# A change to a kernel

A Trainium2 kernel in raw Bass. Each change is traced through the code before it is run; then its result is given, and at the end why.

## The inputs

From the reference program:

~~~python
kernel_name = 'mk_adaln_d1_jaxref_r8_6d5e88'
~~~

The reference program's inputs, by name, type and shape:

~~~text
L0_attn_x: float32 [32, 256, 128]
L0_attn_Wq1: float32 [128, 128]
L0_attn_bq1: float32 [128]
L0_attn_Wk1: float32 [128, 128]
L0_attn_bk1: float32 [128]
L0_attn_Wk2: float32 [128, 128]
L0_attn_bk2: float32 [128]
L0_attn_Wproj: float32 [128, 128]
L0_attn_bproj: float32 [128]
L0_ffn_centroids: float32 [8, 128]
L0_ffn_ln_g: float32 [8, 128]
L0_ffn_ln_b: float32 [8, 128]
L0_ffn_W1: float32 [8, 128, 512]
L0_ffn_b1: float32 [8, 512]
L0_ffn_W2: float32 [8, 512, 128]
L0_ffn_b2: float32 [8, 128]
L0_c: float32 [32, 128]
L0_wmod: float32 [128, 768]
~~~

## The kernel

This version passes the check below. Parts that the changes do not touch are left out, as marked.

~~~python
from contextlib import ExitStack
import numpy as np
import concourse.bass as bass
from concourse import mybir
P = 128
F32 = mybir.dt.float32
BF16 = mybir.dt.bfloat16
I32 = mybir.dt.int32
ALU = mybir.AluOpType
ACT = mybir.ActivationFunctionType
AX = mybir.AxisListType
LN_EPS = 1e-5
CUM_EPS = 1e-6
MA_SLOPE = 0.02
MA_K = 0.02
LN_SCALE = 2.0 ** -44
LN_SHIFT = -44 * 0.6931471805599453
def build_block(nc, x, Wq1, bq1, Wk1, bk1, Wk2, bk2, Wproj, bproj, centroids, ln_g, ln_b,
                W1, b1, W2, b2, cond, wmod, out):
    B, L, D = x.shape
    E, _, F = W1.shape
    T = B * L
    NT = T // P
    CS = 2
    CT = CS * L
    CN = CT // P
    NC = T // CT
    GT = 2 * CN
    LP = L + 1
    FT = 2 * P
    FS = FT // P
    NJ = T // FT + E - 1
# ... lines 33 to 38 stand in the diff
    assert D == P and NC % 2 == 0 and B == 32
    xt = x.rearrange("b l d -> (b l) d").rearrange("(t p) d -> p t d", p=P)
    ot = out.rearrange("b l d -> (b l) d").rearrange("(t p) d -> p t d", p=P)
    W1f = W1.rearrange("e d f -> (e d) f")
    W2f = W2.rearrange("e f d -> (e f) d")
    rows_dram = nc.dram_tensor("expert_rows", ((E + 1) * RS, W), F32, kind="Internal").ap()
# ... lines 45 to 47 left out
    with ExitStack() as ctx:
        def sb(name, shape, dt=F32):
            return ctx.enter_context(nc.sbuf_tensor(name, shape, dt))
        def sem(name):
            return ctx.enter_context(nc.semaphore(name))
        ctx.enter_context(nc.allow_non_contiguous_dma(reason="biases are loaded as columns"))
        ctx.enter_context(nc.allow_low_precision(reason="numbers of slots are whole and below 2^24"))
        bank = [ctx.enter_context(nc.psum_tensor(f"bank{i}", [P, 512], F32)) for i in range(8)]
        ps_x, ps_q, ps_k, ps_k2, ps_proj, ps_z, ps_h, ps_gate = bank
        ident = sb("ident", [P, P])
# ... lines 58 to 68 left out
        neg_half = sb("neg_half", [P, CN])
# ... lines 70 to 72 left out
        wT = sb("wT", [P, 4, P])
        bias_raw = sb("bias_raw", [P, 3])
        bias = sb("bias", [P, 3])
        cent_raw = sb("cent_raw", [E, D])
        centT = sb("centT", [P, E])
        cond_sb = sb("cond_sb", [B, D])
# ... lines 79 to 81 left out
        wmod_sb = sb("wmod_sb", [P, 6 * D])
# ... lines 83 to 88 left out
        shared = sb("shared", [P, max(2 * B * D, NJ * FS * W)])
        wg = shared[:, 0:B * D].rearrange("p (b d) -> p b d", b=B)
        gbp_row = shared[0:1, B * D:2 * B * D].rearrange("p (b d) -> p b d", b=B)
# ... lines 92 to 97 stand in the diff
        x1_sb = sb("x1_sb", [P, 2, CN, D])
        work = sb("work", [P, 13 * 2 * CS * LP])
# ... lines 100 to 105 left out
        xh = sb("xh", [P, 2, CN, D])
        hT = carve([2, CS, LP])
        Kp = carve([2, CS, LP])
        KVp = carve([2, CS, LP])
        tq = carve([2, CS, LP])
        t2 = carve([2, CS, LP])
# ... lines 112 to 118 left out
        Mp = carve([2, CS, LP])
        Ot = sb("Ot", [P, 2, CS, L])
        zz = sb("zz", [P, 2, CN, D])
# ... lines 122 to 131 stand in the diff
        pick_c = sb("pick_c", [P, GT])
        onehot = sb("onehot", [P, GT, E], BF16)
# ... lines 134 to 137 left out
        slots = sb("slots", [P, GT], I32)
# ... lines 139 to 146 left out
        past = sb("past", [P, NJ, E])
        tile_e = sb("tile_e", [P, NJ])
        tile_ec = sb("tile_ec", [P, NJ])
# ... lines 150 to 156 stand in the diff
        mail = sb("mail", [1, 2, 2], I32)
        w1_sb = carve([2, F])
        w2_sb = carve([2, FC, D])
# ... lines 160 to 165 left out
        hid = carve([2, FC, FT])
        yT = carve([2, FT])
        u_sb = carve([2, FS, D])
# ... lines 169 to 175 stand in the diff
        s_const = sem("constants"); s_ident = sem("ident_ready"); s_iota = sem("iota_ready")
        s_pads = sem("pads_ready"); s_zero = sem("leading_columns")
# ... lines 178 to 186 stand in the diff
        s_SR = sem("SR_ready"); s_Oar = sem("Oar_ready"); s_E = sem("E_ready"); s_KE = sem("KE_ready")
        s_S2 = sem("S2_ready"); s_M = sem("M_ready"); s_O = sem("O_ready")
        s_proj = sem("proj_psum"); s_x1 = sem("x1_ready")
        s_zT = sem("zT_psum"); s_h2T = sem("h2T_ready"); s_h2 = sem("h2_psum"); s_row = sem("rows_ready")
        s_gates = sem("logits_psum"); s_oh = sem("onehot_steps"); s_ohr = sem("onehot_ready")
        s_rank = sem("rank_psum"); s_run = sem("run_steps"); s_slot = sem("slots_ready")
        s_scat = [sem(f"rows_scattered{i}") for i in range(2)]
        s_plan = sem("plan_steps"); s_planned = sem("plan_ready"); s_sel = sem("params_psum")
        s_par = sem("params_ready"); s_count = sem("counts_ready"); s_pad_out = sem("pads_out")
        s_mail = sem("mail_ready"); s_read = sem("mail_read")
        s_rin = [sem(f"rows_in{i}") for i in range(2)]
        s_win = [sem(f"expert_in{i}") for i in range(2)]
# ... lines 199 to 202 left out
        b_y = sem("b_y_psum"); b_yT = sem("b_yT_ready"); b_up = sem("b_u_psum"); b_u = sem("b_u_ready")
# ... lines 204 to 208 left out
        def alone(eng):
            eng.sem_inc(s_met[eng], 1)
        def wait(eng, s, value):
            if isinstance(value, int) and value <= 0:
                return
            eng.wait_ge(s, value)
        class At:
            def __init__(self, c, half, par):
                self.c, self.half, self.par = c, half, par
                self.fixed = isinstance(c, int)
            def __add__(self, o):
                k = self.par + o
                return At(self.c + o, self.half + k // 2, k % 2)
            def within(self, n):
                return not self.fixed or 0 <= self.c < n
        def walk(eng, first, lo, hi, last, body):
# ... lines 225 to 244 stand in the diff
            sp.dma_start(wg[:, :, :].rearrange("p b d -> p (b d)"),
                         gates_dram[0].rearrange("b d -> (b d)").partition_broadcast(P)).then_inc(s_gin, 16)
            sp.dma_start(gbp_row[:, :, :].rearrange("o b d -> o (b d)"),
# ... lines 248 to 266 stand in the diff
                    alone(sp)
                    wait(sp, s_x1out[o.par], 16 * o.half)
# ... lines 269 to 275 stand in the diff
            sp.dma_start(rows_dram[E * RS:E * RS + FT, :].rearrange("(s p) w -> p s w", p=P),
                         pad_rows[:, :, :]).then_inc(s_pad_out, 16)
            sp.wait_ge(s_count, 1)
            for e in range(E):
                end = sp.value_load(end_i[0:1, e:e + 1], min_val=e * RS, max_val=e * RS + T)
                sp.dma_start(rows_dram[bass.ds(end, FT), :].rearrange("(s p) w -> p s w", p=P),
                             pad_rows[:, :, :]).then_inc(s_pad_out, 16)
# ... lines 283 to 300 stand in the diff
            ut = u_dram.rearrange("(t p) d -> p t d", p=P)
# ... lines 302 to 307 left out
        def _(pool):
# ... lines 309 to 312 left out
            pool.memset(neg_half[:, :], -0.5).then_inc(s_const, 1)
            pool.memset(ones_row[:, :], 1.0).then_inc(s_const, 1)
            pool.memset(ones_bf[:, :], 1.0).then_inc(s_const, 1)
            pool.memset(lower[:, :], 1.0).then_inc(s_const, 1)
# ... lines 317 to 337 stand in the diff
                                 token_no[:, bass.ds(c * CN, CN)].unsqueeze(2)).then_inc(s_tok, 1)
                wait(pool, s_tok, c + 1)
# ... lines 340 to 380 stand in the diff
            pool.iota(part_i[:, :], pattern=[[0, 1]], base=0, channel_multiplier=1).then_inc(s_iota, 1)
            pool.memset(pad_rows[:, :, :], 0.0).then_inc(s_pads, 1)
            pool.wait_ge(s_pads, 1)
            pool.memset(pad_rows[:, :, D:W].bitcast(I32), T).then_inc(s_pads, 1)
# ... lines 385 to 387 left out
            pool.tensor_copy(tile_no[:, :], iota_j[:, :]).then_inc(s_iota, 1)
            pool.tensor_copy(part_no[:, :], part_i[:, :]).then_inc(s_iota, 1)
            pool.memset(run_mask[:, :].rearrange("p (e t) -> p e t", e=E)[:, :, 0:1], 0.0).then_inc(s_iota, 1)
            for e in range(E):
# ... lines 392 to 401 stand in the diff
                    alone(pool)
                    pool.tensor_copy(mail[0:1, m.par, :],
                                     plan[0:1, bass.ds(m.c, 1), :].rearrange("p o w -> p (o w)")
                                     ).then_inc(s_mail, 1)
# ... lines 406 to 430 left out
        def _(pe):
            pe.wait_ge(s_ident, 2)
            pe.wait_ge(s_w, 64)
# ... lines 434 to 439 stand in the diff
            pe.wait_ge(s_mod_in, 16)
            for n, part in enumerate((0, 1, 3, 4)):
                mm = pe.matmul(ps_k2[:, n * B:(n + 1) * B], wmod_sb[:, part * D:(part + 1) * D], condT[:, :],
                               start=True, stop=True)
            mm.then_inc(s_setup_pe, 1)
            for n, part in enumerate((2, 5)):
                mm = pe.matmul(ps_proj[0:B, n * D:(n + 1) * D], condT[:, :], wmod_sb[:, part * D:(part + 1) * D],
# ... lines 447 to 451 left out
            def ranks(g):
                wait(pe, s_ohr, g + 1)
                oh = onehot[:, :, :].rearrange("p t e -> p e t")
                pe.matmul(ps_gate[:, GT * E:2 * GT * E].rearrange("p (e t) -> p e t", e=E), lower[:, :], oh,
                          start=True, stop=True)
# ... lines 457 to 473 stand in the diff
                        s = t * P // L
                        seq = o.c * CS + s
                        dst = ps_proj[:, t * P:(t + 1) * P]
                        pe.matmul(dst, Ot[:, o.par, s, (t * P) % L:(t * P) % L + P],
                                  wg[:, bass.ds(seq, 1), :].rearrange("p o d -> p (o d)"), start=True, stop=False)
                        mm = pe.matmul(dst, ones_row[:, :],
# ... lines 480 to 494 stand in the diff
                    wait(pe, s_h2T, 2 * z.c)
# ... lines 496 to 510 stand in the diff
                        mm = pe.transpose(ps_h[:, t * P:(t + 1) * P], h2T[:, k, t * P:(t + 1) * P], ident[:, :])
                    mm.then_inc(s_h2, 1)
                    if k == 0:
                        wait(pe, s_slot, z.half)
                    for t in range(CN):
                        at = (k * CN + t) * E
                        mm = pe.matmul(ps_gate[:, at:at + E], h2T[:, k, t * P:(t + 1) * P], centT[:, :],
                                       start=True, stop=True)
# ... lines 519 to 525 stand in the diff
            mm.then_inc(s_sel, 1)
            for s in (s_x1, s_row, s_K, s_tq, s_t2):
                pe.wait_ge(s, NC)
            pe.wait_ge(s_h2T, 2 * NC)
            def expert_tile(j):
# ... lines 531 to 559 left out
                if j.within(NJ):
                    k = j.par
                    for f in range(FC):
# ... lines 563 to 566 left out
                        mm = pe.matmul((ps_q, ps_k)[k][:, 0:FT], w2_sb[:, k, f, :], hid[:, k, f, :],
                                       start=(f == 0), stop=(f == FC - 1))
                    mm.then_inc(b_y, 1)
# ... lines 570 to 592 stand in the diff
            act.wait_ge(s_setup_act, 6)
            def chunk(c):
                n = c + 1
                if n.within(NC):
                    if n.fixed and n.c == 0:
                        act.wait_ge(s_modw, 4)
                    wait(act, s_xT, n.c + 1)
                    wait(act, s_O, n.c - 1)
                    for s in range(CS):
# ... lines 602 to 617 stand in the diff
                    wait(act, s_gates, z.c - 1)
                    for s in range(CS):
# ... lines 620 to 637 stand in the diff
                                   ACT.Copy).then_inc(s_row, 1)
            walk(act, *A_SPAN, chunk)
            act.wait_ge(s_sel, 1)
            act.activation(par[:, :, :], ps_x[:, 0:NV * NJ].rearrange("p (v j) -> p v j", v=NV),
                           ACT.Copy).then_inc(s_par, 1)
# ... lines 643 to 659 stand in the diff
                    wait(act, b_y, j.c - 1)
                    for f in range(2):
                        a = act.activation(hid[:, k, f, :], ps_proj[:, f * FT:(f + 1) * FT], ACT.Relu,
                                           bias=column(3 + f, j.c))
# ... lines 664 to 682 left out
        def _(dve):
            dve.memset(seq_mask[:, :], 1.0).then_inc(s_zero, 1)
            for k, (buf, v) in enumerate(((Kp, CUM_EPS), (KVp, 0.0))):
                dve.memset(buf[:, :, :, 0:1], v).then_inc(s_zero, 1)
            dve.memset(Ep[:, :, :, 0:2], 0.0).then_inc(s_zero, 1)
            dve.memset(Mp[:, :, :, 1:2], 0.0).then_inc(s_zero, 1)
# ... lines 689 to 706 stand in the diff
                dve.tensor_reduce(top[:, :], lg, AX.X, ALU.max).then_inc(s_oh, 1)
# ... lines 708 to 720 left out
            def slots_of(g):
                n = GT * E
                wait(dve, s_rank, g + 1)
                dve.tensor_copy(run_in[:, :, 0:1], run_out[:, :, GT:GT + 1]).then_inc(s_run, 1)
                dve.tensor_copy(run_in[:, :, 1:GT + 1],
                                ps_gate[:, 2 * n:3 * n].rearrange("p (e t) -> p e t", e=E)).then_inc(s_run, 1)
                wait(dve, s_run, 5 * g + 2)
                dve.tensor_tensor_scan(run_out[:, :, :].rearrange("p e t -> p (e t)"), run_mask[:, :],
                                       run_in[:, :, :].rearrange("p e t -> p (e t)"), 0.0, ALU.mult,
                                       ALU.add).then_inc(s_run, 1)
                wait(dve, s_run, 5 * g + 3)
                dve.tensor_tensor(slot_f[:, :, :], ps_gate[:, n:2 * n].rearrange("p (e t) -> p e t", e=E),
                                  run_out[:, :, 0:GT], ALU.add).then_inc(s_run, 1)
                wait(dve, s_run, 5 * g + 4)
                dve.tensor_tensor(slot_m[:, :, :], slot_f[:, :, :], onehot[:, :, :].rearrange("p t e -> p e t"),
                                  ALU.mult).then_inc(s_run, 1)
                wait(dve, s_run, 5 * g + 5)
                for k in range(2):
                    wait(dve, s_scat[k], 16 * CN * g)
                dve.tensor_reduce(slots[:, :], slot_m[:, :, :].rearrange("p e t -> p t e"), AX.X,
                                  ALU.add).then_inc(s_slot, 1)
            def chunk(c):
                here = c.within(NC)
                k = c.par
                if here:
                    if c.fixed and c.c == 0:
                        dve.wait_ge(s_zero, 6)
                    wait(dve, s_K, c.c + 1)
# ... lines 749 to 764 stand in the diff
                    wait(dve, s_xr[o.par], 16 * (o.half + 1))
                    wait(dve, s_x1out[o.par], 16 * o.half)
# ... lines 767 to 788 stand in the diff
                    wait(dve, s_M, c.c + 1)
# ... lines 790 to 806 stand in the diff
                                  ALU.add).then_inc(s_modw, 1)
# ... lines 808 to 817 left out
            dve.wait_ge(s_gabs, 1)
# ... lines 819 to 832 stand in the diff
                step[0] += 1
                ins.then_inc(s_plan, 1)
                dve.wait_ge(s_plan, step[0])
# ... lines 836 to 852 left out
            then(dve.tensor_tensor(is_e[:, :, :], is_e[:, :, :],
                                   shift[:, :].unsqueeze(1).to_broadcast([P, NJ, E + 1]), ALU.mult))
# ... lines 855 to 862 stand in the diff
                    k = j.par
                    wait(dve, b_l1[1], j.c + 1)
                    wait(dve, b_y, j.c - 1)
# ... lines 866 to 934 left out
~~~

## The check

Each version is built for the chip and then run in the instruction-level simulator with its race detector on. The run must end, and the outputs must be finite and agree with the reference within bounds. A version can fail by a data race, a semaphore race, a deadlock, NaN or inf, wrong values, a read of memory that it has not written, or a refusal by the build. The simulator fills memory that was never written with NaN and refuses most reads of bytes that still belong to an earlier tile. The race detector takes semaphore waits and drains, with what follows from them, as order. Queue order serves between TensorE's matmuls and transposes, except in the row-tile case below; on another engine it does not order a compute instruction's write after an earlier compute instruction's read, whatever the distance. It also counts as data races, when nothing orders them, two engines on one PSUM bank and 32-partition quadrant, reads included; two matmuls from different row tiles of one tiling mode into one bank and quadrant; and two Pool instructions in which different Q7 cores both read or both write the same 16 partitions, the cores being counted from each operand's start partition. A wait on an engine's compute instruction covers its earlier compute instructions. Most reads of SBUF or PSUM bytes last written under another tensor's name are refused, padding included.

## Change 1, to the kernel above

~~~diff
--- before.py
+++ after.py
@@ -33,6 +33,7 @@
     FC = F // P
     RS = T + FT
     W = D + 1
+    AHEAD = 3
     NV = 3 + FC
     ISQ = float(D) ** -0.5
     KAPPA = MA_SLOPE * ISQ
@@ -92,6 +93,7 @@
         rows_all = shared[:, 0:NJ * FS * W].rearrange("p (j s w) -> p j s w", j=NJ, s=FS)
         gb_bc = sb("gb_bc", [P, B, D])
         lnbias = sb("lnbias", [P, 1])
+        epsv = sb("epsv", [P, 1])
         params = sb("params", [E, NV * D])
         x_in = sb("x_in", [P, 2, CN, D])
         x_res = sb("x_res", [P, 2, CN, D])
@@ -122,10 +124,10 @@
         h2T = sb("h2T", [P, 2, CT])
         rows = sb("rows", [P, 2, CN, W])
         bn = [sb(f"bn{i}", [P, 2, CN, 6]) for i in range(2)]
-        mv = [sb(f"mv{i}", [P, 2, CN, 2]) for i in range(2)]
-        veps = [sb(f"veps{i}", [P, 2, CN]) for i in range(2)]
-        rstd = [sb(f"rstd{i}", [P, 2, CN]) for i in range(2)]
-        negm = [sb(f"negm{i}", [P, 2, CN]) for i in range(2)]
+        mv = sb("mv", [P, 2, 2, CN, 2])
+        lnv = sb("lnv", [P, 2, 2, CN])
+        rstd = sb("rstd", [P, 2, 2, CN])
+        negm = sb("negm", [P, 2, CN])
         top = sb("top", [P, GT])
         is_top = sb("is_top", [P, GT, E])
         pick = sb("pick", [P, GT])
@@ -150,7 +152,7 @@
         is_e = sb("is_e", [P, NJ, E + 1])
         row_f = sb("row_f", [P, NJ])
         row_g = sb("row_g", [P, NJ])
-        plan = sb("plan", [P, NJ, 2], I32)
+        plan = sb("plan", [P, NJ + AHEAD, 2], I32)
         sel = sb("sel", [E, NJ])
         par = sb("par", [P, NV, NJ])
         used[0] = 0
@@ -169,7 +171,7 @@
         ids = sb("ids", [P, 2, FS], I32)
         uc = carve([4, GT, D])
         x1c = sb("x1c", [P, 4, GT, D])
-        s_w = sem("weights_in"); s_small = sem("small_in"); s_mod_in = sem("mod_in")
+        s_w = sem("weights_in"); s_small = sem("small_in"); s_cond = sem("cond_in"); s_mod_in = sem("mod_in")
         s_x = [sem(f"x_in{i}") for i in range(2)]
         s_xr = [sem(f"x_res{i}") for i in range(2)]
         s_x1out = [sem(f"x1_out{i}") for i in range(2)]
@@ -178,9 +180,9 @@
         s_setup_pe = sem("setup_pe"); s_setup_act = sem("setup_act"); s_modw = sem("mod_ready"); s_lnb = sem("ln_shift_ready")
         s_th = sem("cond_tanh"); s_silu = sem("cond_silu"); s_gate = sem("gate_steps"); s_gabs = sem("gate_abs"); s_ise = sem("is_expert"); s_tok = sem("token_numbers")
         s_gout = sem("gates_out"); s_gin = sem("gates_in"); s_gbin = sem("gb_in"); s_wg = sem("wg_ready")
-        names = ("bn aggr veps rstd negm norm").split()
-        sA = {n: sem("x_" + n) for n in names}
-        sB = {n: sem("z_" + n) for n in names}
+        sA = {n: sem("x_" + n) for n in ("bn", "aggr", "norm")}
+        sB = {n: sem("z_" + n) for n in ("bn", "aggr", "norm")}
+        s_lnv = sem("ln_var_ready"); s_rstd = sem("rstd_ready"); s_negm = sem("neg_mean_ready")
         s_xT = sem("xT_psum"); s_hT = sem("hT_ready"); s_qkv = sem("qkv_psum")
         s_tq = sem("tq_ready"); s_t2 = sem("t2_ready"); s_K = sem("K_ready"); s_KV = sem("KV_ready")
         s_Kc = sem("Kc_ready"); s_Sc = sem("Sc_ready"); s_ln = sem("lnK_ready"); s_R = sem("R_ready")
@@ -225,20 +227,21 @@
             for c in range(first, lo):
                 body(At(c, c // 2, c % 2))
             with eng.Fori(lo // 2, hi // 2) as i:
-                body(At(i * 2, i, 0))
-                body(At(i * 2 + 1, i, 1))
+                at = At(i * 2 + lo % 2, i, lo % 2)
+                body(at)
+                body(at + 1)
             for c in range(hi, last):
                 body(At(c, c // 2, c % 2))
-        A_SPAN = (-2, 6, 14, NC + 4)
-        B_SPAN = (-3, 4, 36, NJ + 2)
+        A_SPAN = (-3, 7, 13, NC + 5)
+        B_SPAN = (-4, 4, 36, NJ + 1)
         s_met = {eng: sem(f"met_{n}") for n, eng in (("pool", nc.gpsimd), ("dve", nc.vector), ("sp", nc.sync))}
         block = ctx.enter_context(nc.Block())
         @block.sync
         def _(sp):
+            for k in range(2):
+                sp.dma_start(x_in[:, k, :, :], xt[:, k * CN:(k + 1) * CN, :]).then_inc(s_x[k], 16)
             for n, w in enumerate((Wq1, Wk1, Wk2, Wproj)):
                 sp.dma_start(w_raw[:, n, :], w).then_inc(s_w, 16)
-            for k in range(2):
-                sp.dma_start(x_in[:, k, :, :], xt[:, k * CN:(k + 1) * CN, :]).then_inc(s_x[k], 16)
             sp.wait_ge(s_gate, 6)
             sp.dma_start(gates_dram.rearrange("g b d -> b g d"), gates[:, :, :]).then_inc(s_gout, 16)
             sp.wait_ge(s_gout, 16)
@@ -248,19 +251,20 @@
                          gates_dram[2].rearrange("b d -> (b d)").partition_broadcast(1)).then_inc(s_gin, 16)
             x1t = x1_dram.rearrange("(t p) d -> p t d", p=P)
             def stream(c):
-                m = c + 2
-                if m.within(NC) and not (m.fixed and m.c < 2):
+                m = c + 4
+                if m.within(NC):
                     wait(sp, sA["norm"], CN * (m.c - 1))
                     alone(sp)
                     wait(sp, s_x[m.par], 16 * m.half)
                     alone(sp)
                     sp.dma_start(x_in[:, m.par, :, :], xt[:, bass.ds(m.c * CN, CN), :]).then_inc(s_x[m.par], 16)
-                if c.within(NC):
-                    wait(sp, s_x1, c.c - 1)
+                n = c + 1
+                if n.within(NC):
+                    wait(sp, s_x1, n.c - 1)
                     alone(sp)
-                    wait(sp, s_xr[c.par], 16 * c.half)
+                    wait(sp, s_xr[n.par], 16 * n.half)
                     alone(sp)
-                    sp.dma_start(x_res[:, c.par, :, :], xt[:, bass.ds(c.c * CN, CN), :]).then_inc(s_xr[c.par], 16)
+                    sp.dma_start(x_res[:, n.par, :, :], xt[:, bass.ds(n.c * CN, CN), :]).then_inc(s_xr[n.par], 16)
                 o = c + (-1)
                 if o.within(NC):
                     wait(sp, s_x1, o.c + 1)
@@ -269,7 +273,7 @@
                     alone(sp)
                     sp.dma_start(x1t[:, bass.ds(o.c * CN, CN), :], x1_sb[:, o.par, :, :]
                                  ).then_inc(s_x1out[o.par], 16)
-            walk(sp, 0, 4, 14, NC + 1, stream)
+            walk(sp, -2, 4, 12, NC + 1, stream)
             sp.dma_start(gb_bc[:, :, :].rearrange("p b d -> p (b d)"),
                          gates_dram[1].rearrange("b d -> (b d)").partition_broadcast(P)).then_inc(s_gbin, 16)
             sp.wait_ge(s_pads, 2)
@@ -283,18 +287,27 @@
             sp.wait_ge(s_pad_out, 16 * (E + 1))
             for k in range(2):
                 sp.wait_ge(s_scat[k], 16 * NT // 2)
-            def load_tile(j):
-                sp.wait_ge(s_mail, j.c + 1)
+            def load_tile(m):
+                sp.wait_ge(s_mail, m.c + 1)
                 alone(sp)
-                r = sp.value_load(mail[0:1, j.par, 1:2], min_val=0, max_val=E * RS)
+                e = sp.value_load(mail[0:1, m.par, 0:1], min_val=0, max_val=E - 1)
+                r = sp.value_load(mail[0:1, m.par, 1:2], min_val=0, max_val=E * RS)
                 sp.sem_inc(s_read, 1)
-                alone(sp)
-                wait(sp, s_rin[j.par], 16 * j.half)
-                alone(sp)
-                sp.dma_start(rows_all[:, bass.ds(j.c, 1), :, :].rearrange("p j s w -> p (j s) w"),
-                             rows_dram[bass.ds(r, FT), :].rearrange("(s p) w -> p s w", p=P)
-                             ).then_inc(s_rin[j.par], 16)
-            walk(sp, 0, 2, 38, NJ, load_tile)
+                if m.within(NJ):
+                    wait(sp, s_rin[m.par], 16 * m.half)
+                    alone(sp)
+                    sp.dma_start(rows_all[:, bass.ds(m.c, 1), :, :].rearrange("p j s w -> p (j s) w"),
+                                 rows_dram[bass.ds(r, FT), :].rearrange("(s p) w -> p s w", p=P)
+                                 ).then_inc(s_rin[m.par], 16)
+                j = m + (-AHEAD)
+                if j.within(NJ):
+                    wait(sp, b_y, j.c - 1)
+                    alone(sp)
+                    sp.dma_start(w1_sb[:, j.par, :], W1f[bass.ds(e * D, D), :]).then_inc(s_win[j.par], 16)
+                    sp.dma_start(w2_sb[:, j.par, :, :],
+                                 W2f[bass.ds(e * F, F), :].rearrange("(k p) d -> p k d", p=P)
+                                 ).then_inc(s_win[j.par], 16)
+            walk(sp, 0, 6, 38, NJ + AHEAD, load_tile)
             for k in range(2):
                 sp.wait_ge(s_uout[k], 16 * FS * ((NJ + 1 - k) // 2))
                 sp.wait_ge(s_x1out[k], 16 * NC // 2)
@@ -317,21 +330,7 @@
             pool.wait_ge(s_const, 4)
             pool.affine_select(out=lower[:, :], in_=lower[:, :], compare_op=ALU.is_gt, fill=0.0,
                                base=0, pattern=[[1, P]], channel_multiplier=-1).then_inc(s_const, 1)
-            def rsqrt_steps(at, s, mv_t, veps_t, rstd_t, negm_t, src, dst):
-                k = at.par
-                wait(pool, s["aggr"], CN * (at.c + 1))
-                alone(pool)
-                pool.tensor_scalar(veps_t[:, k, :], mv_t[:, k, :, 1], LN_EPS, None, ALU.add).then_inc(s["veps"], 1)
-                pool.tensor_scalar(negm_t[:, k, :], mv_t[:, k, :, 0], -1.0, None, ALU.mult).then_inc(s["negm"], 1)
-                wait(pool, s["veps"], at.c + 1)
-                pool.tensor_tensor(rstd_t[:, k, :], veps_t[:, k, :], neg_half[:, :], ALU.pow).then_inc(s["rstd"], 1)
-                wait(pool, s["negm"], at.c + 1)
-                wait(pool, s["rstd"], at.c + 1)
-                alone(pool)
-                for t in range(CN):
-                    pool.tensor_scalar(dst[:, k, t, :], src(t), negm_t[:, k, t:t + 1], rstd_t[:, k, t:t + 1],
-                                       ALU.add, ALU.mult).then_inc(s["norm"], 1)
-            def scatter(c, g, first):
+            def number_rows(c, g, first):
                 wait(pool, s_scat[first], 16 * CN * g)
                 alone(pool)
                 pool.tensor_copy(rows[:, first, :, D:W].bitcast(I32),
@@ -340,41 +339,49 @@
                 wait(pool, s_row, c + 1)
                 wait(pool, s_slot, g + 1)
                 alone(pool)
-                for t in range(CN):
+            def send(c, tiles):
+                for t in tiles:
                     pool.indirect_dma_start(rows_dram, bass.IndirectOffsetOnAxis(
-                        ap=slots[:, first * CN + t:first * CN + t + 1], axis=0),
-                        rows[:, first, t, :], None).then_inc(s_scat[first], 16)
-            def front_and_back(c):
+                        ap=slots[:, c.par * CN + t:c.par * CN + t + 1], axis=0),
+                        rows[:, c.par, t, :], None).then_inc(s_scat[c.par], 16)
+            def chunk(c):
+                s = c + (-5)
+                if s.within(NC):
+                    if s.fixed and s.c == 0:
+                        pool.wait_ge(s_iota, 1)
+                    number_rows(s.c, s.half, s.par)
+                    send(s, range(CN - 1))
                 if c.within(NC):
                     k = c.par
                     wait(pool, s_R, c.c + 1)
                     wait(pool, s_Sc, c.c + 1)
                     pool.tensor_tensor(SRp[:, k, :, 1:LP], Sc[:, k, :, 1:LP], lnK[:, k, :, 1:LP],
                                        ALU.mult).then_inc(s_SR, 1)
-                s = c + (-4)
-                if s.within(NC):
-                    if s.fixed and s.c == 0:
-                        pool.wait_ge(s_iota, 1)
-                    scatter(s.c, s.half, s.par)
-                z = c + (-1)
-                if z.within(NC):
-                    wait(pool, s_zT, z.c - 1)
-                    rsqrt_steps(z, sB, mv[1], veps[1], rstd[1], negm[1],
-                                lambda t: x1_sb[:, z.par, t, :], zz)
                 a = c + 2
                 if a.within(NC):
+                    k = a.par
+                    wait(pool, sA["aggr"], CN * (a.c + 1))
+                    alone(pool)
+                    pool.tensor_scalar(negm[:, k, :], mv[:, k, 0, :, 0], -1.0, 0.0, ALU.mult,
+                                       ALU.add).then_inc(s_negm, 1)
                     wait(pool, s_xT, a.c - 1)
-                    rsqrt_steps(a, sA, mv[0], veps[0], rstd[0], negm[0],
-                                lambda t: x_in[:, a.par, t, :], xh)
+                    wait(pool, s_rstd, a.c + 1)
+                    wait(pool, s_negm, a.c + 1)
+                    alone(pool)
+                    for t in range(CN):
+                        pool.tensor_scalar(xh[:, k, t, :], x_in[:, k, t, :], negm[:, k, t:t + 1],
+                                           rstd[:, k, 0, t:t + 1], ALU.add, ALU.mult).then_inc(sA["norm"], 1)
                 n = c + 1
                 if n.within(NC):
                     k = n.par
                     wait(pool, s_hT, 2 * (n.c + 1))
                     wait(pool, s_K, n.c + 1)
-                    wait(pool, s_zero, 6)
+                    if n.fixed and n.c == 0:
+                        pool.wait_ge(s_zero, 6)
                     pool.tensor_tensor(KVp[:, k, :, 1:LP], Kp[:, k, :, 1:LP], hT[:, k, :, 1:LP],
                                        ALU.mult).then_inc(s_KV, 1)
-            front_and_back(At(-2, -1, 0))
+                if s.within(NC):
+                    send(s, range(CN - 1, CN))
             pool.iota(token_no[:, :], pattern=[[P, NT]], base=0, channel_multiplier=1).then_inc(s_iota, 1)
             pool.iota(iota_i[:, :, :], pattern=[[0, GT], [1, E]], base=-E, channel_multiplier=0).then_inc(s_iota, 1)
             pool.iota(iota_j[:, :], pattern=[[1, NJ]], base=0, channel_multiplier=0).then_inc(s_iota, 1)
@@ -392,10 +399,10 @@
                 pool.memset(run_out[:, e, GT:GT + 1], float(e * RS)).then_inc(s_iota, 1)
             for e in range(E + 1):
                 pool.memset(region[:, e:e + 1], float(e * RS)).then_inc(s_iota, 1)
-            walk(pool, *(-1,) + A_SPAN[1:], front_and_back)
+            walk(pool, *A_SPAN, chunk)
             def expert_step(j):
-                m = j + 3
-                if m.within(NJ):
+                m = j + 4
+                if m.within(NJ + AHEAD):
                     if m.fixed and m.c == 0:
                         pool.wait_ge(s_planned, 2)
                     wait(pool, s_read, m.c - 1)
@@ -434,6 +441,7 @@
             for n in range(4):
                 pe.transpose(ps_q[:, n * P:(n + 1) * P], w_raw[:, n, :], ident[:, :]).then_inc(s_setup_pe, 1)
             pe.wait_ge(s_silu, 1)
+            pe.wait_ge(s_small, 16 * 9)
             pe.transpose(ps_k[:, 0:B], cond_silu[:, :], ident[0:B, 0:B])
             pe.transpose(ps_k[:, B:B + E], cent_raw[:, :], ident[0:E, 0:E]).then_inc(s_setup_pe, 1)
             pe.wait_ge(s_setup_act, 2)
@@ -457,17 +465,22 @@
                 pe.matmul(ps_gate[:, 2 * GT * E:3 * GT * E].rearrange("p (e t) -> p e t", e=E), ones_bf[:, :], oh,
                           start=True, stop=True).then_inc(s_rank, 1)
             def chunk(c):
-                if c.par == 0:
-                    g = c + (-4)
-                    if g.within(NC):
-                        if g.fixed and g.c == 0:
-                            pe.wait_ge(s_const, 5)
-                        ranks(g.half)
+                g = c + (-5)
+                if g.par == 0 and g.within(NC):
+                    if g.fixed and g.c == 0:
+                        pe.wait_ge(s_const, 5)
+                    ranks(g.half)
+                n = c + 1
+                if n.within(NC):
+                    wait(pe, sA["norm"], CN * (n.c + 1))
+                    wait(pe, s_hT, 2 * n.c)
+                    for t in range(CN):
+                        mm = pe.transpose(ps_x[:, t * P:(t + 1) * P], xh[:, n.par, t, :], ident[:, :])
+                    mm.then_inc(s_xT, 1)
                 o = c + (-1)
                 if o.within(NC):
                     if o.fixed and o.c == 0:
                         pe.wait_ge(s_wg, 1)
-                        pe.wait_ge(s_gin, 32)
                     wait(pe, s_O, o.c + 1)
                     wait(pe, s_x1, o.c)
                     for t in range(CN):
@@ -480,15 +493,13 @@
                                        gbp_row[:, bass.ds(seq, 1), :].rearrange("p o d -> p (o d)"),
                                        start=False, stop=True)
                     mm.then_inc(s_proj, 1)
-                n = c + 1
                 if n.within(NC):
-                    k = n.par
-                    wait(pe, sA["norm"], CN * (n.c + 1))
-                    wait(pe, s_hT, 2 * n.c)
-                    for t in range(CN):
-                        mm = pe.transpose(ps_x[:, t * P:(t + 1) * P], xh[:, k, t, :], ident[:, :])
-                    mm.then_inc(s_xT, 1)
-                z = c + (-2)
+                    wait(pe, s_hT, 2 * (n.c + 1))
+                    for m, (dst, free) in enumerate(((ps_k, s_K), (ps_q, s_tq), (ps_k2, s_t2))):
+                        wait(pe, free, n.c)
+                        pe.matmul(dst[:, :], wT[:, (1, 0, 2)[m], :], hT[:, n.par, :, 1:LP],
+                                  start=True, stop=True).then_inc(s_qkv, 1)
+                z = c + (-3)
                 if z.within(NC):
                     k = z.par
                     wait(pe, sB["norm"], CN * (z.c + 1))
@@ -496,15 +507,6 @@
                     for t in range(CN):
                         mm = pe.transpose(ps_z[:, t * P:(t + 1) * P], zz[:, k, t, :], ident[:, :])
                     mm.then_inc(s_zT, 1)
-                if n.within(NC):
-                    k = n.par
-                    wait(pe, s_hT, 2 * (n.c + 1))
-                    for m, (dst, free) in enumerate(((ps_q, s_tq), (ps_k2, s_t2), (ps_k, s_K))):
-                        wait(pe, free, n.c)
-                        pe.matmul(dst[:, :], wT[:, (0, 2, 1)[m], :], hT[:, k, :, 1:LP],
-                                  start=True, stop=True).then_inc(s_qkv, 1)
-                if z.within(NC):
-                    k = z.par
                     wait(pe, s_h2T, 2 * (z.c + 1))
                     wait(pe, s_row, z.c)
                     for t in range(CN):
@@ -519,7 +521,7 @@
                     mm.then_inc(s_gates, 1)
             walk(pe, *A_SPAN, chunk)
             pe.wait_ge(s_planned, 1)
-            pe.wait_ge(s_small, 16 * 10)
+            pe.wait_ge(s_small, 16 * 9)
             for n in range(NV):
                 mm = pe.matmul(ps_x[:, n * NJ:(n + 1) * NJ], params[:, n * D:(n + 1) * D], sel[:, :],
                                start=True, stop=True)
@@ -570,23 +572,24 @@
             walk(pe, *B_SPAN, expert_tile)
         @block.scalar
         def _(act):
-            act.dma_start(cond_sb[:, :], cond).then_inc(s_small, 16)
+            act.dma_start(cond_sb[:, :], cond).then_inc(s_cond, 16)
+            act.dma_start(wmod_sb[:, :], wmod).then_inc(s_mod_in, 16)
             act.dma_start(cent_raw[:, :], centroids).then_inc(s_small, 16)
             for n, v in enumerate((bq1, bk2, bk1)):
                 act.dma_start(bias_raw[:, n:n + 1], v.rearrange("(p o) -> p o", o=1)).then_inc(s_small, 16)
-            act.dma_start(wmod_sb[:, :], wmod).then_inc(s_mod_in, 16)
             act.dma_start(bproj_bc[:, :], bproj.partition_broadcast(B)).then_inc(s_small, 16)
             act.dma_start(params[:, 0:D], ln_g).then_inc(s_small, 16)
             act.dma_start(params[:, D:2 * D], ln_b).then_inc(s_small, 16)
             act.dma_start(params[:, 2 * D:3 * D], b2).then_inc(s_small, 16)
             act.dma_start(params[:, 3 * D:NV * D], b1).then_inc(s_small, 16)
-            act.wait_ge(s_small, 16 * 10)
+            act.wait_ge(s_cond, 16)
             act.activation(cond_th[:, :], cond_sb[:, :], ACT.Tanh, scale=0.5).then_inc(s_th, 1)
             act.wait_ge(s_setup_pe, 4)
             act.activation(wT[:, :, :], ps_q[:, :].rearrange("p (n d) -> p n d", n=4), ACT.Copy).then_inc(s_setup_act, 1)
             act.wait_ge(s_setup_pe, 5)
             act.activation(condT[:, :], ps_k[:, 0:B], ACT.Copy, scale=0.5).then_inc(s_setup_act, 1)
             act.activation(centT[:, :], ps_k[:, B:B + E], ACT.Copy).then_inc(s_setup_act, 1)
+            act.wait_ge(s_small, 16 * 9)
             act.mul(bias[:, 0:1], bias_raw[:, 0:1], 0.5).then_inc(s_setup_act, 1)
             act.mul(bias[:, 1:2], bias_raw[:, 1:2], 0.5 * MA_K * ISQ).then_inc(s_setup_act, 1)
             act.copy(bias[:, 2:3], bias_raw[:, 2:3]).then_inc(s_setup_act, 1)
@@ -602,16 +605,42 @@
                         act.activation(hT[:, n.par, s, 1:LP], ps_x[:, s * L:(s + 1) * L], ACT.Identity,
                                        bias=mod[:, 0, bass.ds(n.c * CS + s, 1)],
                                        scale=mod[:, 1, bass.ds(n.c * CS + s, 1)]).then_inc(s_hT, 1)
+                k = c.par
+                a, y = c + 2, c + (-2)
+                kinds = slice(0 if a.within(NC) else 1, 2 if y.within(NC) else 1)
                 if c.within(NC):
-                    k = c.par
-                    if c.fixed and c.c == 0:
-                        act.wait_ge(s_lnb, 1)
                     wait(act, s_Kc, c.c + 1)
                     act.activation(lnK[:, k, :, :], Kc[:, k, :, :], ACT.Ln, scale=LN_SCALE).then_inc(s_ln, 1)
+                if a.within(NC) or y.within(NC):
+                    if c.fixed and c.c == -2:
+                        act.wait_ge(s_lnb, 2)
+                    if a.within(NC):
+                        wait(act, sA["aggr"], CN * (a.c + 1))
+                    if y.within(NC):
+                        wait(act, sB["aggr"], CN * (y.c + 1))
+                        wait(act, sB["norm"], CN * (y.c - 1))
+                    if a.within(NC):
+                        wait(act, sA["norm"], CN * (a.c - 1))
+                    act.activation(lnv[:, k, kinds, :], mv[:, k, kinds, :, 1], ACT.Ln, bias=epsv[:, :]
+                                   ).then_inc(s_lnv, 1)
+                if c.within(NC):
                     wait(act, s_ln, c.c + 1)
                     act.activation(lnK[:, k, :, :], lnK[:, k, :, :], ACT.Exp, scale=-1.0,
                                    bias=lnbias[:, :]).then_inc(s_R, 1)
-                z = c + (-2)
+                if a.within(NC) or y.within(NC):
+                    wait(act, s_lnv, c.c + 3)
+                    act.activation(rstd[:, k, kinds, :], lnv[:, k, kinds, :], ACT.Exp, scale=-0.5
+                                   ).then_inc(s_rstd, 1)
+                if n.within(NC):
+                    for m, (src, dst, f, b, scale, done) in enumerate((
+                            (ps_k, Kp, ACT.Exp, 2, 1.0, s_K), (ps_q, tq, ACT.Tanh, 0, 0.5, s_tq),
+                            (ps_k2, t2, ACT.Tanh, 1, 0.5 * MA_K * ISQ, s_t2))):
+                        wait(act, s_qkv, 3 * n.c + m + 1)
+                        if n.fixed and n.c == 0 and m == 0:
+                            act.wait_ge(s_zero, 6)
+                        act.activation(dst[:, n.par, :, 1:LP], src[:, :].rearrange("p (s l) -> p s l", s=CS), f,
+                                       bias=bias[:, b:b + 1], scale=scale).then_inc(done, 1)
+                z = c + (-3)
                 if z.within(NC):
                     k = z.par
                     wait(act, s_zT, z.c + 1)
@@ -620,18 +649,6 @@
                         act.activation(h2T[:, k, s * L:(s + 1) * L], ps_z[:, s * L:(s + 1) * L], ACT.Identity,
                                        bias=mod[:, 2, bass.ds(z.c * CS + s, 1)],
                                        scale=mod[:, 3, bass.ds(z.c * CS + s, 1)]).then_inc(s_h2T, 1)
-                if n.within(NC):
-                    k = n.par
-                    for m, (src, dst, f, scale, done) in enumerate((
-                            (ps_q, tq, ACT.Tanh, 0.5, s_tq), (ps_k2, t2, ACT.Tanh, 0.5 * MA_K * ISQ, s_t2),
-                            (ps_k, Kp, ACT.Exp, 1.0, s_K))):
-                        wait(act, s_qkv, 3 * n.c + m + 1)
-                        if n.fixed and n.c == 0 and m == 2:
-                            act.wait_ge(s_zero, 6)
-                        act.activation(dst[:, k, :, 1:LP], src[:, :].rearrange("p (s l) -> p s l", s=CS), f,
-                                       bias=bias[:, m:m + 1], scale=scale).then_inc(done, 1)
-                if z.within(NC):
-                    k = z.par
                     wait(act, s_h2, z.c + 1)
                     wait(act, s_scat[k], 16 * CN * z.half)
                     act.activation(rows[:, k, :, 0:D], ps_h[:, :].rearrange("p (t d) -> p t d", t=CN),
@@ -643,17 +660,7 @@
             act.wait_ge(s_par, 1)
             def column(v, j):
                 return par[:, v, bass.ds(j, 1)]
-            act.wait_ge(s_planned, 2)
             def expert_tile(j):
-                n = j + 1
-                if n.within(NJ):
-                    e = act.value_load(plan[0:1, bass.ds(n.c, 1), 0:1].rearrange("p o w -> p (o w)"),
-                                       min_val=0, max_val=E - 1)
-                    wait(act, b_y, n.c - 1)
-                    act.dma_start(w1_sb[:, n.par, :], W1f[bass.ds(e * D, D), :]).then_inc(s_win[n.par], 16)
-                    act.dma_start(w2_sb[:, n.par, :, :],
-                                  W2f[bass.ds(e * F, F), :].rearrange("(k p) d -> p k d", p=P)
-                                  ).then_inc(s_win[n.par], 16)
                 if j.within(NJ):
                     k = j.par
                     wait(act, b_l1[0], j.c + 1)
@@ -689,18 +696,18 @@
             dve.wait_ge(s_zero, 1)
             dve.memset(seq_mask[:, :].rearrange("p (s l) -> p s l", s=CS)[:, :, 0:1], 0.0).then_inc(s_zero, 1)
             dve.memset(lnbias[:, :], LN_SHIFT).then_inc(s_lnb, 1)
-            def stats(at, s, src, bn_t, mv_t):
+            dve.memset(epsv[:, :], LN_EPS).then_inc(s_lnb, 1)
+            def stats(at, s, src, kind):
+                k = at.par
+                for t in range(CN):
+                    dve.bn_stats(bn[kind][:, k, t, :], src[:, k, t, :]).then_inc(s["bn"], 1)
+            def means(at, s, kind):
                 k = at.par
                 wait(dve, s["norm"], CN * (at.c - 1))
-                for t in range(CN):
-                    dve.bn_stats(bn_t[:, k, t, :], src[:, k, t, :]).then_inc(s["bn"], 1)
                 wait(dve, s["bn"], CN * (at.c + 1))
                 alone(dve)
                 for t in range(CN):
-                    dve.bn_aggr(mv_t[:, k, t, :], bn_t[:, k, t, :]).then_inc(s["aggr"], 1)
-            def first_stats(a):
-                wait(dve, s_x[a.par], 16 * (a.half + 1))
-                stats(a, sA, x_in, bn[0], mv[0])
+                    dve.bn_aggr(mv[:, k, kind, t, :], bn[kind][:, k, t, :]).then_inc(s["aggr"], 1)
             def group_of(g):
                 wait(dve, s_gates, 2 * (g + 1))
                 lg = ps_gate[:, 0:GT * E].rearrange("p (t e) -> p t e", e=E)
@@ -749,16 +756,18 @@
                     dve.tensor_tensor_scan(Kc[:, k, :, :].rearrange("p s l -> p (s l)"), seq_mask[:, :],
                                            Kp[:, k, :, :].rearrange("p s l -> p (s l)"), 0.0,
                                            ALU.mult, ALU.add).then_inc(s_Kc, 1)
+                s = c + (-5)
+                if s.par == 0 and s.within(NC):
+                    slots_of(s.half)
+                if here:
                     wait(dve, s_KV, c.c + 1)
                     dve.tensor_tensor_scan(Sc[:, k, :, :].rearrange("p s l -> p (s l)"), seq_mask[:, :],
                                            KVp[:, k, :, :].rearrange("p s l -> p (s l)"), 0.0,
                                            ALU.mult, ALU.add).then_inc(s_Sc, 1)
-                s = c + (-4)
-                if s.par == 0 and s.within(NC):
-                    slots_of(s.half)
-                a = c + 2
+                a = c + 3
                 if a.within(NC):
-                    first_stats(a)
+                    wait(dve, s_x[a.par], 16 * (a.half + 1))
+                    stats(a, sA, x_in, 0)
                 o = c + (-1)
                 if o.within(NC):
                     wait(dve, s_proj, o.c + 1)
@@ -767,22 +776,44 @@
                     wait(dve, sB["norm"], CN * (o.c - 1))
                     dve.tensor_tensor(x1_sb[:, o.par, :, :], ps_proj[:, :].rearrange("p (t d) -> p t d", t=CN),
                                       x_res[:, o.par, :, :], ALU.add).then_inc(s_x1, 1)
+                if a.within(NC):
+                    means(a, sA, 0)
+                if o.within(NC):
                     wait(dve, s_x1, o.c + 1)
-                    stats(o, sB, x1_sb, bn[1], mv[1])
+                    stats(o, sB, x1_sb, 1)
+                    means(o, sB, 1)
+                y = c + (-2)
+                def normalise(t):
+                    if y.within(NC):
+                        if t == 0:
+                            wait(dve, sB["aggr"], CN * (y.c + 1))
+                            wait(dve, s_rstd, y.c + 5)
+                            wait(dve, s_zT, y.c - 1)
+                        dve.tensor_scalar(zz[:, y.par, t, :], x1_sb[:, y.par, t, :], mv[:, y.par, 1, t, 0:1],
+                                          rstd[:, y.par, 1, t:t + 1], ALU.subtract, ALU.mult
+                                          ).then_inc(sB["norm"], 1)
                 if here:
                     wait(dve, s_SR, c.c + 1)
                     dve.scalar_tensor_tensor(out=Oar[:, k, :, 1:LP], in0=tq[:, k, :, 1:LP], scalar=1.0,
                                              in1=SRp[:, k, :, 1:LP], op0=ALU.add, op1=ALU.mult).then_inc(s_Oar, 1)
+                normalise(0)
+                if here:
                     wait(dve, s_Oar, c.c + 1)
                     dve.scalar_tensor_tensor(out=Ep[:, k, :, 2:LP], in0=Oar[:, k, :, 1:L], scalar=-0.5,
                                              in1=hT[:, k, :, 2:LP], op0=ALU.mult, op1=ALU.add).then_inc(s_E, 1)
+                normalise(1)
+                if here:
                     wait(dve, s_E, c.c + 1)
                     dve.scalar_tensor_tensor(out=Ep[:, k, :, 2:LP], in0=t2[:, k, :, 1:L], scalar=1.0,
                                              in1=Ep[:, k, :, 2:LP], op0=ALU.add, op1=ALU.mult).then_inc(s_KE, 1)
+                normalise(2)
+                if here:
                     wait(dve, s_KE, c.c + 1)
                     dve.tensor_tensor_scan(S2[:, k, :, :].rearrange("p s l -> p (s l)"), seq_mask[:, :],
                                            Ep[:, k, :, :].rearrange("p s l -> p (s l)"), 0.0,
                                            ALU.mult, ALU.add).then_inc(s_S2, 1)
+                normalise(3)
+                if here:
                     wait(dve, s_S2, c.c + 1)
                     dve.scalar_tensor_tensor(out=Mp[:, k, :, 2:LP], in0=tq[:, k, :, 1:L], scalar=1.0,
                                              in1=S2[:, k, :, 2:LP], op0=ALU.add, op1=ALU.mult).then_inc(s_M, 1)
@@ -790,17 +821,21 @@
                     wait(dve, s_proj, c.c - 1)
                     dve.scalar_tensor_tensor(out=Ot[:, k, :, :], in0=Mp[:, k, :, 1:LP], scalar=0.5 * KAPPA,
                                              in1=Oar[:, k, :, 1:LP], op0=ALU.mult, op1=ALU.add).then_inc(s_O, 1)
-                r = c + (-2)
+                    if c.fixed and c.c == 0:
+                        dve.wait_ge(s_gin, 32)
+                        dve.wait_ge(s_setup_act, 1)
+                        dve.tensor_tensor(wg[:, :, :], wg[:, :, :], wT[:, 3:4, :].to_broadcast([P, B, D]),
+                                          ALU.mult).then_inc(s_wg, 1)
+                r = c + (-3)
                 if r.par == 1 and r.within(NC):
                     if r.fixed and r.c == 1:
                         dve.wait_ge(s_iota, 9 + 2 * E + 1)
                     group_of(r.half)
-            dve.wait_ge(s_small, 16 * 10)
+            chunk(At(-3, -2, 1))
+            chunk(At(-2, -1, 0))
             dve.wait_ge(s_th, 1)
             dve.scalar_tensor_tensor(out=cond_silu[:, :], in0=cond_th[:, :], scalar=1.0, in1=cond_sb[:, :],
                                      op0=ALU.add, op1=ALU.mult).then_inc(s_silu, 1)
-            first_stats(At(0, 0, 0))
-            first_stats(At(1, 0, 1))
             dve.wait_ge(s_setup_pe, 6)
             for n in range(4):
                 dve.tensor_scalar(mod[:, n, :], ps_k2[:, n * B:(n + 1) * B], float(n % 2), None,
@@ -819,14 +854,11 @@
             dve.scalar_tensor_tensor(out=gates[:, 0:2, :], in0=gate_sign[:, :, :], scalar=-1.0,
                                      in1=gate_abs[:, :, :], op0=ALU.add, op1=ALU.mult).then_inc(s_gate, 1)
             dve.wait_ge(s_gate, 4)
+            dve.wait_ge(s_small, 16 * 9)
             dve.tensor_tensor(gates[:, 2, :], gates[:, 0, :], bproj_bc[:, :], ALU.mult).then_inc(s_gate, 1)
             dve.wait_ge(s_gate, 5)
             dve.tensor_scalar(gates[:, 0, :], gates[:, 0, :], 0.5, None, ALU.mult).then_inc(s_gate, 1)
-            dve.wait_ge(s_gin, 32)
-            dve.wait_ge(s_setup_act, 1)
-            dve.tensor_tensor(wg[:, :, :], wg[:, :, :], wT[:, 3:4, :].to_broadcast([P, B, D]),
-                              ALU.mult).then_inc(s_wg, 1)
-            walk(dve, *(0,) + A_SPAN[1:], chunk)
+            walk(dve, -1, *A_SPAN[1:], chunk)
             dve.wait_ge(s_slot, NT // GT)
             step = [0]
             def then(ins):
@@ -855,8 +887,9 @@
             then(dve.tensor_reduce(row_f[:, :], is_e[:, :, :], AX.X, ALU.add))
             then(dve.scalar_tensor_tensor(out=row_g[:, :], in0=tile_no[:, :], scalar=float(FT), in1=row_f[:, :],
                                           op0=ALU.mult, op1=ALU.add))
-            then(dve.tensor_copy(plan[:, :, 0], tile_ec[:, :]))
-            dve.tensor_scalar(plan[:, :, 1], row_g[:, :], float(E * RS), None, ALU.min).then_inc(s_planned, 1)
+            then(dve.memset(plan[:, :, :], 0.0))
+            then(dve.tensor_copy(plan[:, AHEAD:, 0], tile_ec[:, :]))
+            dve.tensor_scalar(plan[:, 0:NJ, 1], row_g[:, :], float(E * RS), None, ALU.min).then_inc(s_planned, 1)
             dve.wait_ge(s_par, 1)
             def expert_tile(j):
                 if j.within(NJ):
~~~

### Trace

1. Inventory.
   - `AHEAD = 3`; `epsv`; `mv`, `lnv`, `rstd` merged with a kind axis; `negm` is single.
   - `plan` grows to NJ+3 rows.
   - `s_cond` split from `s_small`; `s_lnv`, `s_rstd`, `s_negm` new.
   - `walk` accepts odd `lo`; A_SPAN is (-3,7,13,NC+5), B_SPAN is (-4,4,36,NJ+1).
   - SP: x loads first, `m = c + 4`, `n = c + 1`, expert weights moved here.
   - Pool: no LN for z, split scatter at lag 5, iotas before the walk, mail at `j + 4`.
   - PE: ranks at lag 5, z at lag 3, K product first, `s_gin` wait dropped.
   - ACT: Ln/Exp for rstd, new order, weight loads removed.
   - DVE: stats at c+3, `normalise`, `wg` in chunk 0, `plan` memset.

2. Does the odd walk give the right numbers? B=32 and CS=2 give NC=16. `ps_k[:, :]` is 512 wide and holds CS*L, so CN=4. For lo=7, hi=13, i runs 3..5: `At(7,3,1)`, then `at + 1` has k=2, half 4, par 0, c=8. The loop covers 7..12 and the static tail starts at 13. Offsets inside reach 2 (c-5) and 15 (c+3), both in range. The last c is 20, where s=15. For SP, c=4..11 gives m at most 15, and c=16 gives o=15. For even lo nothing changes.

3. Small-load counts. `s_small` now carries cent, three biases, bproj and four params: nine, matching `16 * 9` in PE, ACT and DVE. `cond_sb` is read on DVE after `s_th`, which ACT raised after `s_cond` 16. `bproj_bc` has its own wait before the product, and `cent_raw` has one before the PE transpose.

4. Startup cycle? SP waits `s_gate` 6 before x(2). DVE runs chunks -3 and -2 on the preloaded x(0), x(1), then the gate steps, then chunk -1, which needs x(2). SP stream(-2) waits norm 4. Pool chunk -2 supplies it after `s_rstd` 1, from ACT chunk -2, which needs `s_lnb` 2 and aggr(0). All of these are before DVE chunk -1. No cycle. `wg` waits `s_gin` 32 at the end of DVE chunk 0; PE first needs it at c=1. `s_wg` also covers `gbp_row`, since DVE waited `s_gin` before it.

5. Rstd counts. ACT issues one Ln and one Exp for each c from -2 to 17, so after c both stand at c+3. Pool waits `a.c + 1` = c+3; DVE waits `y.c + 5` = c+3. `kinds`: c=-2..1 gives 0:1, c=2..13 gives 0:2, c=14..17 gives 1:2. Indices a=c+2 and y=c-2 share c's parity. Every byte of `mv` read has aggr(a) or aggr(y) waited.

6. Can Ln overwrite `lnv` while Exp of c-2 still reads it on the same engine? Queue order does not cover it. At c=0, the wait `sA["norm"] >= 4` means Pool finished norm(0), which waited that Exp. At c=14 no A wait exists, but `sB["norm"] >= 44` covers norm(10), which waited the count of chunk 12. The same waits protect `rstd` from its Pool and DVE readers.

7. `stats` lost its norm wait. Is `bn` overwritten before bn_aggr of two earlier has read it? A side, a=2: `s_x[0] >= 32` is met by a DMA that SP issued after norm(0), hence after aggr(0). B side: `sB["norm"] >= CN*(o.c-1)` precedes x1 and stats, and normalise(o-2) waited aggr. `means` keeps the norm wait for `mv`. `negm` is written after aggr(a), which follows norm(a-2). Closed.

8. `zz` and `x1_sb`. Normalise(y) waits `s_zT >= y.c-1`, so the older transpose is done; four calls cover CN=4. x1 data were waited on by `s_x1` a chunk earlier, and rewriting x1_sb waits norm and `s_x1out`. The `[P, 1]` scalars are both fp32, so they share a dtype, as the Trainium skill's Vector page requires.

9. Steady chunk c=9, cycle search. DVE: Kc(9), slots_of(2), Sc(9), x1(8), Oar(9), normalise(7), O(9). slots_of(2) needs rank 3, from PE at c=9 after group_of(2) at DVE c=8, and scatters of group 1, finished at Pool c=8. Pool c=9 needs that slot, then R(9). ACT's R(9) needs Kc(9) and aggr of x(11), z(7), both from DVE c=8. PE gates(6) waits `s_slot >= 3`, which DVE gives early in c=9, so the `ps_gate` bank is not shared with its reader. ACT row(6) waits scatter(4), whose last tile Pool sends after KV(10); K(10) precedes row(6) on ACT. No loop.

10. Reordered products. `ps_k` uses wT 1, bias 2, Exp; `ps_q` uses 0, 0; `ps_k2` uses 2, 1. They match the old pairs, with counts 3n+m+1 on both sides. Overwriting Kp, tq, t2 for n is covered by ACT's earlier `s_O >= n.c-1`. The pad-column wait moved to m==0, where Kp is now written.

11. Prefetch buffers. x_in for m waits norm(m-2), after its stats. x_res for n waits `s_x1 >= n.c-1`. `number_rows` waits scatters; DVE rewrites `slots` only after both scatter counts, including the late tile.

12. Plan and mail. `plan[:, AHEAD:, 0]` has NJ rows; the memset is waited on by `then` before both copies, and fills the remaining words. At m, e is tile m-3's expert and r is tile m's row, so weights go to slot j=m-3. Pool's last m is NJ+2, at step NJ-2; SP's walk ends there too. In SP's loop m runs 6..37; the old loop already relied on 37 being below NJ. `s_read` is raised after both loads of registers. The dropped `alone` stood between a `sem_inc` and a wait; `sem_inc(s_read, 1)` is itself an instruction.

13. Weights into the carved region. SP's DMA follows `s_mail`, hence `s_planned` 2, and SP's own waits for all scatters, so readers of hT, Kp and tq are finished. Reuse waits `b_y >= j.c-1`, covering the product of j-2 and its earlier matmuls. ACT lost its `s_planned` wait, but `hid` is written only after `b_l1`, which printed dependencies place behind rows and weights. Pool's mail for j+3 is issued in step j-1, ahead of PE's need.

14. B_SPAN's upper end falls from NJ+2 to NJ+1. Is a last trip lost? Printed stages act on j or ahead of j. Output stages sit in left-out lines; a stage at j-2 would lose its last tile and leave SP's `s_uout` wait unmet. The printed code does not show one, so this cannot be decided.

15. Weighing. No printed line leaves an unordered access or an unmet wait. The riskiest new access is the joint Ln/Exp on `lnv` and `rstd`, closed by the two norm waits before it. The residual risk is the shortened expert walk, which would hang. The forecast is a pass.

Verdict before the run: it passes the check (chance of passing: 77 in 100).

### Result

The version passed the check.

## Why change 1 passed

A near version deadlocked:

~~~text
DeadlockException: Deadlock detected!
simulate(): machine quiescent with 13 timeline(s) still parked — deadlock:
  Core 0: DVE waits for SP, SP waits for DVE.
  The program has branches, so an instruction said to be still to come may never run.
  Core 0: DVE is stuck at I-3281 (BNStats, kernel.py:702): x_in0 (Sem104) is 32 and must be >= 48. SP I-87 (DMACopy, kernel.py:260) would add 16, but comes 5 instructions after I-80, where SP is stuck; 1 more instruction would add to it.
[cut]
~~~

From that version to this one:

~~~diff
--- before.py
+++ after.py
@@ -252,6 +252,6 @@
             x1t = x1_dram.rearrange("(t p) d -> p t d", p=P)
             def stream(c):
-                m = c + 2
-                if m.within(NC) and not (m.fixed and m.c < 2):
+                m = c + 4
+                if m.within(NC):
                     wait(sp, sA["norm"], CN * (m.c - 1))
                     alone(sp)
@@ -259,10 +259,11 @@
                     alone(sp)
                     sp.dma_start(x_in[:, m.par, :, :], xt[:, bass.ds(m.c * CN, CN), :]).then_inc(s_x[m.par], 16)
-                if c.within(NC):
-                    wait(sp, s_x1, c.c - 1)
+                n = c + 1
+                if n.within(NC):
+                    wait(sp, s_x1, n.c - 1)
                     alone(sp)
-                    wait(sp, s_xr[c.par], 16 * c.half)
+                    wait(sp, s_xr[n.par], 16 * n.half)
                     alone(sp)
-                    sp.dma_start(x_res[:, c.par, :, :], xt[:, bass.ds(c.c * CN, CN), :]).then_inc(s_xr[c.par], 16)
+                    sp.dma_start(x_res[:, n.par, :, :], xt[:, bass.ds(n.c * CN, CN), :]).then_inc(s_xr[n.par], 16)
                 o = c + (-1)
                 if o.within(NC):
@@ -273,5 +274,5 @@
                     sp.dma_start(x1t[:, bass.ds(o.c * CN, CN), :], x1_sb[:, o.par, :, :]
                                  ).then_inc(s_x1out[o.par], 16)
-            walk(sp, 0, 4, 14, NC + 1, stream)
+            walk(sp, -2, 4, 12, NC + 1, stream)
             sp.dma_start(gb_bc[:, :, :].rearrange("p b d -> p (b d)"),
                          gates_dram[1].rearrange("b d -> (b d)").partition_broadcast(P)).then_inc(s_gbin, 16)
~~~

The tightest point is the x prefetch beside DVE's new `a = c + 3`. In chunk c, DVE waits for x(c+3) before it computes x1(c-1).

The near version loaded `m = c + 2`, so x(4) came in stream(2). Before that, stream(1) has o=0 and executes `wait(sp, s_x1, o.c + 1)`, which needs `s_x1` 1. DVE raises that in chunk 1 only after its wait for x(4), 16·(2+1)=48. The message shows exactly this: x_in0 is 32 (x(0) and x(2)) and must be 48, with SP stuck ahead of the DMA that would add 16. That SP's blocked wait is the `s_x1` one is likely; the message does not name it.

Here `m = c + 4` puts x(4) in stream(0), ahead of stream(1)'s `s_x1` wait, and `walk(sp, -2, ...)` supplies x(2) and x(3). Stream(0) waits for A norm 12, up to norm(2), which Pool gives in chunk 0. In general x(c+3) is issued in stream(c-1), and the waits before it need nothing from DVE chunk c.

The old kernel had `a = c + 2` on DVE with the same SP lead, and x(c+2) waited for `s_x1` only up to c-1, from chunk c-1. The deciding rule comes from the code: in-order queues must not each wait on the other's later instruction.

On a chip. No chip run of this version is shown, and a pass in the simulator leaves that open.

The trace in hindsight. The forecast was right. Steps 4 and 11 came nearest: step 4 followed only x(2) at startup, and step 11 checked buffer reuse. Step 9's cycle search left SP out, so x(c+3) against `s_x1` was never tested, and step 15 named the joint Ln/Exp as the riskiest access instead. Step 13 rested partly on left-out lines for `b_l1`, and step 14 left the shortened B_SPAN undecided; the pass settles in the simulator that no needed trip was lost.

To carry over. When a consumer's prefetch distance grows, check that the loading queue issues that load before any wait whose increment the consumer makes after its own wait for the load; trace one startup trip and one steady trip.
